# A change to a kernel

A Trainium2 kernel in raw Bass. Each change is traced through the code before it is run; then its result is given, and at the end why.

## The inputs

From the reference program:

~~~python
kernel_name = 'mk_flamingo_gated_d2_seqx_r8_944c7f'
~~~

The reference program's inputs, by name, type and shape:

~~~text
x: float32 [4, 256, 256]
ctx_2048: float32 [4, 256, 256]
mask_BxS2_ik0: int32 [4, 256]
g_xattn: float32 [2]
g_ffn: float32 [2]
L0_xattn_Wq: float32 [256, 256]
L0_xattn_bq: float32 [256]
L0_xattn_Wk: float32 [256, 256]
L0_xattn_bk: float32 [256]
L0_xattn_Wv: float32 [256, 256]
L0_xattn_bv: float32 [256]
L0_xattn_Wo: float32 [256, 256]
L0_xattn_bo: float32 [256]
L0_xattn_ln_gamma: float32 [256]
L0_xattn_ln_beta: float32 [256]
L0_xattn_residual_scale: float32 []
L0_ffn_W1: float32 [7, 256, 256]
L0_ffn_Wg: float32 [7, 256, 256]
L0_ffn_W2: float32 [7, 256, 256]
L0_ffn_Ws1: float32 [256, 256]
L0_ffn_Wsg: float32 [256, 256]
L0_ffn_Ws2: float32 [256, 256]
L0_ffn_gate_w: float32 [256, 7]
L0_ffn_gate_b: float32 [7]
L0_ffn_biases: float32 [7]
L1_xattn_Wi: float32 [768, 16]
L1_xattn_bi: float32 [16]
L1_xattn_Wf: float32 [768, 16]
L1_xattn_bf: float32 [16]
L1_xattn_ln_scale: float32 [256]
L1_ffn_w_gate: float32 [1024, 256]
L1_ffn_w_up: float32 [1024, 256]
L1_ffn_w_down: float32 [256, 1024]
~~~

## The kernel

This version passes the check below. Parts that the changes do not touch are left out, as marked.

~~~python
from contextlib import ExitStack
import numpy as np
import concourse.bass as bass
from concourse import mybir
P = 128
F32, F32R, BF16, U32, I32, F8 = (mybir.dt.float32, mybir.dt.float32r, mybir.dt.bfloat16, mybir.dt.uint32, mybir.dt.int32,
                                 mybir.dt.float8e4)
ALU = mybir.AluOpType
ACT = mybir.ActivationFunctionType
AX = mybir.AxisListType
K_TERM = (0, 0, 0, 1, 1, 1, 2, 2)
Q_TERM = (0, 1, 2, 0, 1, 2, 0, 1)
# ... lines 13 to 15 left out
ROOT_SEED, ROOT_C, ROOT_K = 0x5F370000, 2.989, 0.503195
# ... lines 17 to 19 left out
    def add(self, instruction):
        instruction.then_inc(self.sem, 1)
        self.n += 1
        return self.n
    def wait(self, n=None):
        self.engine.wait_ge(self.sem, self.n if n is None else n)
# ... lines 26 to 31 left out
def turned_by(*what):
    return 1 + max(TURNS.index(t) for t in what)
# ... lines 34 to 39 left out
tanh_steps = lambda w: sum(v // 2 not in SILU_STEPS for v in range(w + 1))
PE_WORK = dict(gate=1, up=1, out=1, score=1, values=1, cell_score=1, cell_values=1, gate_up=1, down=1)
def weave(main, side, keep=False):
    work = [sum(PE_WORK.get(name, 0) for name, _ in (m if isinstance(m, list) else [m])) for m in main]
    out, done, passed = [], 0, 0
    for m, w in zip(main, work):
        out.append(m)
        passed += w
        upto = len(side) * passed // (sum(work) or 1)
        out += side[done:upto]
        done = max(done, upto)
    out += side[done:]
# ... lines 52 to 54 left out
def step_order(NX):
    st = lambda name, *ix: [(name, i) for i in (ix or (0,))]
    plan = st("key_masks") + st("ln_in", 0) + st("turn", 0, 1, 2) + st("bias_turn") + st("project", 0) + st("turn", 3)
    plan += st("ln_out", 0) + st("project", 2) + st("turn", 4, 5) + st("mask_turn") + st("project", 1)
# ... lines 59 to 75 left out
    plan += st("ln_out", 1) + flat(attention(1)) + st("v_project", 1) + st("tanh")
# ... lines 77 to 81 left out
    plan += st("delta_in", 0) + second[0] + st("delta_out", 0) + second[1] + second[2] + st("ln_in", 2) + second[3] + st("ln_out", 2)
    plan += st("xt", 0) + second[4] + st("route", 0)
    def expert(k, mx=None):
        now = st("gate", 2 * k) + st("up", 2 * k)
        if SPLIT_FROM < k + 1 < 2 * NX:
            now += st("w_split", k + 1)
        if k:
            now += st("out", 2 * k - 2)
        if mx is not None and mx < 12:
            now += st("mx_quantise", mx)
# ... lines 92 to 101 left out
    plan += st("w_split", 3) + st("x_split", 0)
    chain = st("delta_in", 1) + st("delta_out", 1) + st("ln_in", 3) + st("ln_out", 3)
    plan += weave(expert(3, 0) + expert(4, 1) + expert(5, 2), chain)
    plan += weave(expert(6, 3), st("xt", 1) + st("route", 1)) + st("x_split", 1) + expert(7, 4)
    def cells(g, first=0, more=()):
        units = []
        for j in range(8):
# ... lines 109 to 114 left out
            if g > first:
                if j == 2:
                    u = st("cell_values", g - 1) + u + st("cell_values_copy", g - 1)
                if j == 5:
                    u = st("turn3", g - 1) + u + st("cell_normalise", g - 1)
            units.append(u + (more[j] if j < len(more) else []))
        return units
    def cells_end(g):
        return [st("cell_values", g) + st("cell_values_copy", g), st("turn3", g) + st("cell_normalise", g)]
    def prepare(n):
        return st("ln_in", 4 + n) + st("ln_out", 4 + n) + st("xt", 2 + n) + st("q_high", 2 * n, 2 * n + 1) \
            + st("gate_rows", n) + st("q_split", 2 * n) + st("gate_math", n) + st("q_split", 2 * n + 1)
    def finish(b):
        return [st("cell_in", b), st("cell_mid", b), st("cell_out", b), st("ln_in", 6 + b), st("ln_out", 6 + b)]
# ... lines 129 to 135 left out
    plan += st("out", 30, 31) + st("accumulate", 30, 31) + st("quantise", 0)
    line = [(2, 0), (3, 1), (4, 2), (5, None), (6, 3), (7, 4), (8, None), (9, 5), (10, 6), (11, 7)]
    def stage_d(j):
# ... lines 139 to 147 left out
        return [now("last", 4, True) + early, part(0), part(1) + late, now("quantise", 0) + now("down", 3, True)]
    ready = prepare(1)
    plan += ready[:2] + st("q_turn", 0) + st("quantise", 1) + flat(stage_d(0)[:3]) + ready[2:] + st("q_turn", 1) + flat(stage_d(0)[3:]) + st("turn_gates", 1)
# ... lines 151 to 158 left out
def flamingo_layers(nc, a, out):
    B, S, D = a["x"].shape
    NT = B * S // P
    KC = D // P
    H = 16
    HD = D // H
# ... lines 165 to 168 left out
    HALF = 512
    NH = B * S // HALF
    TH = HALF // P
    VS = HD + 1
    LN_EPS, CELL_EPS = 1e-5, 1e-6
    with ExitStack() as ctx_:
# ... lines 175 to 182 left out
        x = sb("x", [P, NT, D])
        ctx = sb("ctx", [P, NT, D])
        ctxT = sb("ctxT", [P, KC, NT * P])
        xnT = sb("xnT", [P, KC, NT * P])
        tok = sb("tok", [P, NT, D])
        wT = sb("wT", [P, 4, KC, D])
# ... lines 189 to 193 left out
        wexp = sb("wexp", [P, WR, 3, KC, D])
# ... lines 195 to 208 left out
        wdT = sb("wdT", [P, NI // P, D], BF16)
# ... lines 210 to 226 left out
        arows = sb("arows", [P, 4, D])
        bv, bo, lng, lnb = (arows[:, q, :] for q in range(4))
        lsc = sb("lsc", [P, D])
# ... lines 230 to 245 left out
        mv = sb("mv", [P, NT, 2])
        ve = sb("ve", [P, 8, TH])
        ri = sb("ri", [P, 8, TH])
        ru = sb("ru", [P, 2, TH])
        dve_ = sb("dve_", [P, 2, TH])
        dri = sb("dri", [P, 2, TH])
        lg = sb("lg", [P, 8, TH, NE])
        lgs = sb("lgs", [P, 6, TH])
        cmp_ = sb("cmp_", [P, 2, TH, NE, NE])
# ... lines 255 to 260 left out
        hst = lambda q, b: hstat[:, q, b, :]
# ... lines 262 to 269 left out
        q_batch = {0: 0, 1: 1, 5: 2, 8: 3}.get
        q_tile = {2: 0, 3: 1, 4: 2, 6: 3, 7: 4, 9: 5, 10: 6, 11: 7}.get
        NQ = NT + B
        q_wide = lambda k: 2 * D if q_tile(k) is None else NI
        def q_source(k):
            if q_tile(k) is not None:
                return inter[:, q_tile(k) % 2, :]
            return tok[:, 2 * q_batch(k):2 * q_batch(k) + 2, :].rearrange("p t d -> p (t d)")
        dexp_slot = lambda w: dexp[:, w % 2, :] if w < 32 or w % 4 < 2 else silu_sb[:, w % 2, 0:384]
        probs_r = sb_rounded("probs_r", [P, 2, HC, 2 * S], "probs")
        tok_r = sb_rounded("tok_r", [P, NT, D], "tok")
        parts_r = sb_rounded("parts_r", [P, KC, HALF], "parts")
        xnT_r = sb_rounded("xnT_r", [P, KC, NT * P], "xnT")
        wexp_r = sb_rounded("wexp_r", [P, WR, 3, KC, D], "wexp")
        w_high = [probs_r[:, q, :, 384:512] for q in range(2)]
        x_high = [tok_r[:, TH * n:TH * n + TH, :].rearrange("p i d -> p (i d)").rearrange("p (c t) -> p c t", c=KC)
                  for n in range(2)]
        x_low = [parts_r[:, :, :], xnT_r[:, :, HALF:2 * HALF]]
        bank = ctx_.enter_context(nc.psum_tensor("bank", [P, 8, 512], F32))
        part_dram = nc.dram_tensor("part_dram", (2, 4, 3, P, HALF), BF16, kind="Internal").ap()
        names = """ctx_loaded0 ctx_loaded1 x_loaded0 x_loaded1 qkb_loaded mask_loaded bv_loaded small_loaded late_loaded router_loaded gate_loaded
            idf_made idb_made vones_made consts_made gscaled tanh_done x_beta
            mask_copied later_made small_turned bias_placed mask_placed
            turned evacuated projected kmask_made key_rows0 key_rows1 query_rows0 query_rows1 v_projected v_placed
            normed xt_turned xt_evacuated ck_stored cq_stored
            scores_done exp_done clamp_done pv_done pv_copied t1_done ctx_normed t2_done t2_copied
            wo_done wo_biased
# ... lines 297 to 303 stand in the diff
        names += [f"{n}_loaded{i}" for n in ("wg", "w2") for i in range(WR)]
        names += [f"{n}_stacked{u}" for n in "kq" for u in range(4)]
        s = {n: sem(n) for n in names}
        block = ctx_.enter_context(nc.Block())
        tiles = lambda ap: ap.rearrange("b s d -> (b s) d").rearrange("(i p) d -> p i d", p=P)
        rows = lambda ap: ap.rearrange("(c p) d -> p c d", p=P)
        x_dram, ctx_dram, out_dram = tiles(a["x"]), tiles(a["ctx_2048"]), tiles(out)
        def stack_load(eng, dst, slot, which, unit, terms, signal):
            for g in range(8):
                src = part_dram[which, unit, terms[g]].rearrange("(j r) t -> r j t", r=16)
                eng.dma_start(dst[16 * g:16 * g + 16, slot, :, :], src).then_inc(signal, 16)
        def load_weight(eng, w):
            eng.dma_start(wraw[:, w, :, :], rows(a["L0_xattn_" + W_NAMES[w]])).then_inc(s[f"w_loaded{w}"], 16)
        def store_parts(eng, which, u, signal, count):
            eng.dma_start(part_dram[which, u].rearrange("a p t -> p a t"), parts[:, u, :, :]).then_inc(s[signal], 16)
            eng.wait_ge(s[signal], 16 * count)
        def score_probs(u):
            g, jj = u // 4, u % 4
            heads = probs[:, g % 2, :, :].rearrange("p (r a) t -> p a r t", a=2)
            return heads[:, jj % 2, 2 * (jj // 2):2 * (jj // 2) + 2, :]
        def group(g):
            return g // 4, g // 2 % 2, 2 * (g // 4) + g % 2, (g % 2) * S
        def cell_group(g):
            return g // 4, g % 2, g // 2, (g // 2 % 2) * S, 2 * (g // 4) + g % 2
        small_loads = [
            (rs[:, :], a["L0_xattn_residual_scale"].partition_broadcast(P)),
            (gates[:, 0:2], a["g_xattn"].partition_broadcast(P)), (gates[:, 2:4], a["g_ffn"].partition_broadcast(P)),
            (lng[:, :], a["L0_xattn_ln_gamma"].partition_broadcast(P)), (lnb[:, :], a["L0_xattn_ln_beta"].partition_broadcast(P)),
            (bo[:, :], a["L0_xattn_bo"].partition_broadcast(P)), (lsc[:, :], a["L1_xattn_ln_scale"].partition_broadcast(P)),
            (gb[:, :], a["L0_ffn_gate_b"].partition_broadcast(P)), (gbias[:, :], a["L0_ffn_biases"].partition_broadcast(P)),
        ]
        NSMALL = len(small_loads)
        NK = 2 * (NE + 1)
        NMX = 12
        plan = step_order(NE + 1)
        ln_order = [i for name, i in plan if name == "ln_out"]
        project_order = [i for name, i in plan if name == "project"]
        def projected_by(u):
            return project_order.index(u) + 1
        def ln_tiles(k):
            return range(TH * (k % 2), TH * (k % 2) + TH) if k < 6 else range(2 * (k - 6), 2 * (k - 6) + 2)
# ... lines 345 to 351 stand in the diff
            load_ctx(0)
            load_weight(sp, 0)
            load_weight(sp, 2)
            load_ctx(1)
            sp.dma_start(bv[:, :], a["L0_xattn_bv"].partition_broadcast(P)).then_inc(s["bv_loaded"], 16)
            for dst, src in small_loads[:3]:
                sp.dma_start(dst, src, allow_slow_non_contiguous=True).then_inc(s["small_loaded"], 16)
            for dst, src in small_loads[3:]:
                sp.dma_start(dst, src, allow_slow_non_contiguous=True).then_inc(s["late_loaded"], 16)
            sp.dma_start(gw[:, :, :], rows(a["L0_ffn_gate_w"])).then_inc(s["router_loaded"], 16)
            def load_expert(k, which):
                e = k % (NE + 1)
                for j in which:
                    src = a["L0_ffn_Ws" + "1g2"[j]] if e == 0 else a["L0_ffn_W" + "1g2"[j]][e - 1]
                    signal = s[f"w2_loaded{k % WR}" if j == 2 else f"wg_loaded{k % WR}"]
                    sp.dma_start(wexp[:, k % WR, j, :, :], rows(src)).then_inc(signal, 16)
            def load_mx(i):
                if i < 8:
                    src = a["L1_ffn_w_" + ("gate" if i < 4 else "up")].rearrange("(r p) d -> p r d", p=P)[:, 2 * (i % 4):2 * (i % 4) + 2, :]
# ... lines 371 to 389 left out
            def mx_quantise(i):
# ... lines 391 to 393 left out
            def q_split(u):
                sp.wait_ge(s[f"q_split{u % 2}"], u // 2 + 1)
                store_parts(sp, 0, u, "cq_stored", u + 1)
                if u >= 2:
                    sp.wait_ge(s["qk_done"], 8 * (u + 1))
# ... lines 399 to 405 left out
            def cell_values(g):
                if g in (2, 3):
                    sp.wait_ge(s["qk_done"], 8 * (g + 1))
# ... lines 409 to 413 left out
            steps = dict(up=up, out=out, mx_quantise=mx_quantise, q_split=q_split, ln_in=ln_in,
                         cell_values=cell_values, last=last)
            for name, i in plan:
                if name in steps:
                    steps[name](i)
            sp.wait_ge(s["out_stored"], 16 * NT)
        @block.gpsimd
        def _(gp):
# ... lines 422 to 428 left out
            for j, bb in enumerate(("bk", "bq")):
# ... lines 430 to 435 left out
            blocks = lambda ap: ap.unsqueeze(2).broadcast_to([P, ap.shape[1], 32])
            def mx_quantise(i):
# ... lines 438 to 441 left out
                seq.add(gp.tensor_tensor(y, y, grid, ALU.subtract))
# ... lines 443 to 446 left out
            def quantise(k):
# ... lines 448 to 459 left out
            gp.tensor_scalar(lsc[:, :], lsc[:, :], tg[:, 1:2], 1.0, ALU.mult, ALU.mult).then_inc(s["gscaled"], 1)
            seq.wait(k)
            gp.wait_ge(s["normed"], NT)
            for i in range(TH):
                gp.tensor_tensor(x[:, i, :], x[:, i, :], lnb[:, :], ALU.add).then_inc(s["x_beta"], 1)
            for i in range(TH, NT):
# ... lines 466 to 481 left out
            for b in range(B):
                for j, nm in enumerate(("bi", "bf")):
                    gp.dma_start(bif[32 * b:32 * b + H, j:j + 1], a["L1_xattn_" + nm].rearrange("(h o) -> h o", o=1)).then_inc(s["gate_loaded"], 16)
            for j, nm in enumerate(("Wi", "Wf")):
                for r in range(3):
                    gp.dma_start(wgi[:, r, :, j, :], a["L1_xattn_" + nm][r * D:(r + 1) * D, :].rearrange("(c p) h -> p c h", p=P)).then_inc(s["gate_loaded"], 16)
            gp.wait_ge(s["evacuated"], len(TURNS))
            gp.wait_ge(s["a_done"], 2)
            for u in range(4):
# ... lines 491 to 494 left out
                seq.add(gp.tensor_tensor(rest, src, parts[:, u, 0, :], ALU.subtract))
# ... lines 496 to 498 left out
                gp.tensor_tensor(parts[:, u, 2, :], rest, parts[:, u, 1, :], ALU.subtract).then_inc(s["kl1"], 1)
# ... lines 500 to 509 left out
            for i in range(NT):
                gp.tensor_scalar(vaug[:, i, 0:H * VS].rearrange("p (h v) -> p h v", v=VS)[:, :, 0:HD],
                                 ctx[:, i, :].rearrange("p (h v) -> p h v", v=HD), 1.0, 1.0, ALU.mult, ALU.mult).then_inc(s["ctx_v_placed"], 1)
            def w_split(k):
                gp.wait_ge(s["w_high_ready"], k - SPLIT_FROM + 1)
                raw = wexp[:, k % WR, 0:2, :, :].rearrange("p j c d -> p (j c d)").rearrange("p (q o) -> p q o", o=P)
                low = wexp_r[:, k % WR, 0:2, :, :].rearrange("p j c d -> p (j c d)").rearrange("p (q o) -> p q o", o=P)
                gp.tensor_tensor(low, raw, w_high[k % 2].bitcast(F32), ALU.subtract).then_inc(s["w_low_ready"], 1)
            def x_split(n):
                gp.wait_ge(s["x_high_ready"], n + 1)
                gp.wait_ge(s["logits_done"], n + 1)
                if n == 0:
                    gp.wait_ge(s["ck_stored"], 16 * 4)
                gp.tensor_tensor(x_low[n], xnT[:, :, HALF * n:HALF * n + HALF], x_high[n].bitcast(F32),
                                 ALU.subtract).then_inc(s["x_low_ready"], 1)
            def q_split(u):
                if u % 2 == 0:
                    return
                n, c = u // 2, u % 2
                gp.wait_ge(s["qh1"], u + 1)
                seq.add(gp.tensor_tensor(mt1, xnT[:, c, HALF * n:HALF * n + HALF], parts[:, u, 0, :], ALU.subtract))
                seq.wait()
# ... lines 532 to 542 stand in the diff
        @block.tensor
        def _(pe):
            read_by = {}
            def claim(b, reader, count):
                if b in read_by:
                    pe.wait_ge(*read_by[b])
                read_by[b] = (s[reader], count)
            def warm_up():
                pe.wait_ge(s["idb_made"], 1)
                for _ in range(8):
                    pe.matmul(bank[:, 6, :].rearrange("p (q t) -> p q t", q=4), identb[:, :],
                              identb[:, :].unsqueeze(1).broadcast_to([P, 4, P]), start=True, stop=True)
            def bias_turn(_):
                pe.wait_ge(s["qkb_loaded"], 32)
                claim(7, "bias_placed", 3)
                pe.transpose(bank[:, 7, 0:2 * KC], bias_rows, identf[0:2 * KC, 0:2 * KC]).then_inc(s["small_turned"], 1)
            def mask_turn(_):
                pe.wait_ge(s["mask_copied"], 1)
                claim(7, "mask_placed", 1)
                pe.transpose(bank[:, 7, 0:NT], mask_f, identf[0:NT, 0:NT]).then_inc(s["small_turned"], 1)
            def turn(f):
# ... lines 564 to 568 left out
                if kind == "ctx":
                    n, c = at
                    pe.wait_ge(s[f"ctx_loaded{n}"], 16)
                    blocks = [ctx[:, TH * n + q, P * c:P * c + P] for q in range(4)]
                elif kind == "x":
                    n, c = at
                    pe.wait_ge(s["normed"], normed_by(n))
                    blocks = [tok[:, TH * n + q, P * c:P * c + P] for q in range(4)]
# ... lines 577 to 580 left out
                for q, blk in enumerate(blocks):
# ... lines 582 to 593 left out
            def v_project(w):
                pe.wait_ge(s["evacuated"], turned_by(("w", 2), ("ctx", w // 2, 0), ("ctx", w // 2, 1)))
                claim(4 + w % 2, "v_placed", w + 1)
                for t in range(2):
                    for k in range(KC):
                        i = 2 * w + t
                        m = pe.matmul(bank[:, 4 + w % 2, D * t:D * t + D], ctxT[:, k, P * i:P * i + P], wT[:, 2, k, :],
# ... lines 601 to 641 left out
            def turn2(g):
# ... lines 643 to 645 left out
                for tt in range(2):
                    m = pe.transpose(bank[:, 7, P * tt:P * tt + P], tok[:, 2 * b + tt, P * c:P * c + P], identf[:, :])
                m.then_inc(s["t2_done"], 1)
            def wo(w):
# ... lines 650 to 653 left out
                for t in range(2):
                    for k in range(KC):
                        i = 2 * w + t
                        m = pe.matmul(bank[:, bk, D * t:D * t + D], xnT[:, k, P * i:P * i + P], wT[:, 3, k, :],
                                      start=(k == 0), stop=(k == KC - 1))
                m.then_inc(s["wo_done"], 1)
            def xt(u):
                use, n = 1 + u // 2, u % 2
                pe.wait_ge(s["normed"], normed_by(2 * use + n))
                for c in range(KC):
                    claim(XT_BANK[u] + c, "xt_evacuated", 2 * u + c + 1)
                    for q in range(4):
                        m = pe.transpose(bank[:, XT_BANK[u] + c, P * q:P * q + P], tok[:, 4 * n + q, P * c:P * c + P], identf[:, :])
                    m.then_inc(s["xt_turned"], 1)
            def route(n):
# ... lines 669 to 671 left out
                for t in range(TH):
                    for k in range(KC):
                        i = TH * n + t
# ... lines 675 to 677 left out
            def half_hidden(w, bk, reader, count, done):
# ... lines 679 to 681 left out
                for kk in range(KC):
# ... lines 683 to 689 left out
                    for q, (lhs, rhs) in enumerate(terms):
                        mm = pe.matmul(bank[:, bk, :], lhs, rhs, start=(kk == 0 and q == 0),
                                       stop=(kk == KC - 1 and q == len(terms) - 1))
                mm.then_inc(s[done], 1)
# ... lines 694 to 704 left out
            def out(o):
# ... lines 706 to 709 left out
                for t in range(2):
                    for m in range(2):
                        col = P * (2 * pair + t)
                        mm = pe.matmul(bank[:, 2 + pair, D * t:D * t + D], hid[k % 2][m][:, col:col + P],
# ... lines 714 to 733 left out
            def turn_gates(n):
# ... lines 735 to 738 left out
                for q, row in enumerate((2, 5)):
# ... lines 740 to 743 left out
            def cell_exponent(w):
# ... lines 745 to 747 left out
                claim(bk, "d_done", 2 * (w + 1))
                pe.wait_ge(s["mb_ready"], 3 * 2 * (n + 1))
                hot = sel[:, HC * c + j:HC * c + j + 1].broadcast_to([96, P])
# ... lines 751 to 753 left out
                pe.matmul(bank[:, bk, S:384], hot, mb[:, b, P:S], start=False, stop=True,
                          skip_group_check=True).then_inc(s["e_done"], 1)
            def cell_score(w):
# ... lines 757 to 759 left out
                claim(bk, "c_done", w + 1)
# ... lines 761 to 763 left out
                pe.matmul(bank[:, bk, S:384], krep[:, slot, j, col + P:col + S], qrep[:, slot, j, col + P:col + S],
                          start=True, stop=True).then_inc(s["qk_done"], 1)
            def cell_values(g):
                _, c, b, _, _ = cell_group(g)
                pe.wait_ge(s["c_done"], 8 * (g + 1))
                if g == 0:
                    pe.wait_ge(s["ctx_v_placed"], NT)
                claim(6, "pvc_copied", g + 1)
# ... lines 772 to 780 left out
                m.then_inc(s["pvc_done"], 1)
            def turn3(g):
                pe.wait_ge(s["pvc_copied"], g + 1)
                claim(7, "h_placed", g + 1)
                turn_heads(pvs[:, g % 2, :], s["t3_done"])
            def q_turn(k):
# ... lines 787 to 790 left out
                b = q_batch(k)
# ... lines 792 to 810 left out
            def down(i):
                pe.wait_ge(s["it_copied"], i + 1)
                claim(4 + i % 2, "x_final", i + 1)
                for k in range(8):
                    m = pe.matmul(bank[:, 4 + i % 2, 0:D], itT[:, i % 2, k, :], wdT[:, k, :], start=(k == 0), stop=(k == 7))
                m.then_inc(s["dn_done"], 1)
            warm_up()
            steps = dict(bias_turn=bias_turn, mask_turn=mask_turn, turn=turn, project=project, v_project=v_project, score=score, values=values, turn1=turn1, turn2=turn2,
# ... lines 819 to 821 left out
            for name, i in plan:
                if name in steps:
                    steps[name](i)
        @block.scalar
        def _(act):
# ... lines 827 to 839 left out
            def bias_turn(_):
                act.wait_ge(s["small_turned"], 1)
                act.wait_ge(s["kmask_made"], 2)
                for parity in range(2):
                    act.activation(bkm[:, parity, :], bank[:, 7, 0:KC], ACT.Copy, scale=kmask[:, parity:parity + 1]).then_inc(s["bias_placed"], 1)
                act.activation(bqk[:, :, :].rearrange("p j c -> p (j c)"), bank[:, 7, 0:2 * KC], ACT.Copy).then_inc(s["bias_placed"], 1)
            def project(u):
# ... lines 847 to 856 left out
                for parity in range(2):
                    act.activation(krows[:, parity, c, HALF * n:HALF * n + HALF], bank[:, PROJECT_BANK[u], :], ACT.Identity,
                                   bias=bkm[:, parity, c:c + 1], scale=kmask[:, parity:parity + 1]).then_inc(s[f"key_rows{c}"], 1)
# ... lines 860 to 862 left out
            def score(u):
# ... lines 864 to 870 left out
                act.activation(score_probs(u), bank[:, bk:bk + 2, :], ACT.Exp,
                               scale=1.0 / float(np.sqrt(HD))).then_inc(s["exp_done"], 1)
            def w_split(k):
# ... lines 874 to 880 left out
            def x_split(n):
# ... lines 882 to 889 left out
            def cell_values_copy(g):
                act.wait_ge(s["pvc_done"], g + 1)
                if g >= 2:
                    act.wait_ge(s["t3_done"], g - 1)
                act.activation(pvs[:, g % 2, :], bank[:, 6, :], ACT.Copy).then_inc(s["pvc_copied"], 1)
# ... lines 895 to 906 left out
            def gate(w):
# ... lines 908 to 911 left out
                act.activation(silu_sb[:, w % 2, :], bank[:, 0, :], ACT.Silu if direct else ACT.Tanh, scale=1.0 if direct else 0.5).then_inc(s["sigmoid_done"], 1)
# ... lines 913 to 930 left out
            def gate_rows(n):
                r = slice(64 * n, 64 * n + 64)
                act.wait_ge(s["gate_z"], n + 1)
                k = seq.add(act.activation(gtmp[r, 5, :], gtmp[r, 5, :], ACT.Exp, scale=-1.0))
                seq.wait(k)
                act.activation(gtmp[r, 5, :], gtmp[r, 5, :], ACT.Ln, bias=1.0).then_inc(s["gate_abs"], 1)
            def gate_math(n):
                r = slice(64 * n, 64 * n + 64)
                act.wait_ge(s["em_in"], n + 1)
                act.activation(gtmp[r, 5, :], gtmp[r, 1, :], ACT.Exp, scale=-1.0).then_inc(s["em_out"], 1)
# ... lines 941 to 943 left out
            def cell_exponent(w):
# ... lines 945 to 947 left out
                act.wait_ge(s["e_done"], w + 1)
                act.wait_ge(s["ge_copied"], n + 1)
                if w >= 2:
                    act.wait_ge(s["c_done"], w - 1 if w < 36 else w - 3)
                row = 32 * (b % 2) + HC * c + j
                act.activation(dexp_slot(w)[:, 0:S], bank[:, bk, 0:S], ACT.Exp,
                               bias=geT[:, n, 0, 0, row:row + 1]).then_inc(s["d_done"], 1)
                act.activation(dexp_slot(w)[:, S:384], bank[:, bk, S:384], ACT.Exp,
                               bias=geT[:, n, 0, 1, row:row + 1]).then_inc(s["d_done"], 1)
            def cell_in(n):
                act.wait_ge(s["h_centred"], n + 1)
                act.activation(mt[:, n % 2, :], tok[:, 2 * n:2 * n + 2, :].rearrange("p t d -> p (t d)"), ACT.Square).then_inc(s["h_squared"], 1)
            def q_turn(k):
                act.wait_ge(s["q_turned"], k + 1)
                b = q_batch(k)
                if b is not None:
                    act.activation(xqT[:, :, S * b:S * b + S], bank[:, 6, 0:S].bitcast(BF16).rearrange("p (c t) -> p c t", c=2),
                                   ACT.Copy).then_inc(s["xqt_copied"], 1)
                    return
                i = q_tile(k)
                if i >= 2:
                    act.wait_ge(s["dn_done"], i - 1)
                act.activation(itT[:, i % 2, :, :].rearrange("p k t -> p (k t)"), bank[:, 6 + i % 2, :].bitcast(BF16),
                               ACT.Copy).then_inc(s["it_copied"], 1)
            def gate_up(y):
                act.wait_ge(s["gu_done"], y + 1)
                if y >= 2:
                    act.wait_ge(s["inter_ready"], y - 1)
                act.activation(sil2[:, y % 2, :], bank[:, 2 * (y % 2), :], ACT.Silu).then_inc(s["sil_done"], 1)
            steps = dict(turn=turn, project=project, tanh=tanh, score=score, values_copy=values_copy, turn2_copy=turn2_copy,
                         bias_turn=bias_turn, cell_values_copy=cell_values_copy, w_split=w_split, x_split=x_split, xt=xt, route=route,
                         gate=gate, mx_turn=mx_turn, q_high=q_high, gate_rows=gate_rows, gate_math=gate_math,
                         turn_gates=turn_gates, cell_exponent=cell_exponent, cell_in=cell_in, q_turn=q_turn, gate_up=gate_up)
            for name, i in plan:
                if name in steps:
                    steps[name](i)
# ... lines 984 to 990 stand in the diff
                seq.add(v.tensor_tensor(g, w, y, ALU.mult))
                seq.wait()
                seq.add(v.tensor_tensor(u, g, y, ALU.mult))
                seq.wait()
                seq.add(v.scalar_tensor_tensor(g, u, ROOT_C, g, ALU.subtract, ALU.mult))
                seq.add(v.scalar_tensor_tensor(y, u, ROOT_C, y, ALU.subtract, ALU.mult))
                seq.wait()
                seq.add(v.tensor_tensor(u, g, y, ALU.mult))
                seq.wait()
# ... lines 1000 to 1012 stand in the diff
                seq.wait(m)
                for i in tiles:
# ... lines 1015 to 1029 stand in the diff
                if u not in (1, 2, 3):
                    return
                v.wait_ge(s["bias_placed"], 3)
                v.wait_ge(s["projected"], projected_by(u))
                src = bank[:, PROJECT_BANK[u], :]
                if u % 2 == 1:
                    v.tensor_scalar(qrows[:, c, HALF * n:HALF * n + HALF], src, bqk[:, 1, c:c + 1], None,
                                    ALU.add).then_inc(s["query_rows0"], 1)
                    return
                for parity in range(2):
                    v.tensor_scalar(krows[:, parity, 1, HALF * n:HALF * n + HALF], src, bqk[:, 0, 1:2], kmask[:, parity:parity + 1],
                                    ALU.add, ALU.mult).then_inc(s["key_rows1"], 1)
            def key_masks(_):
                v.wait_ge(s["idf_made"], 1)
                strips = identf[:, :].rearrange("p (r a d) -> p a r d", a=2, d=HD)
                for parity in range(2):
                    v.tensor_reduce(kmask[:, parity:parity + 1], strips[:, parity, :, :], AX.XY, ALU.add).then_inc(s["kmask_made"], 1)
                v.wait_ge(s["kmask_made"], 2)
            def mask_turn(_):
                v.wait_ge(s["mask_loaded"], 16)
# ... lines 1050 to 1055 left out
            def v_project(w):
# ... lines 1057 to 1060 left out
                v.tensor_tensor(vaug[:, 2 * w:2 * w + 2, 0:H * VS].rearrange("p t (h v) -> p t h v", v=VS)[:, :, :, 0:HD],
                                bank[:, 4 + w % 2, :].rearrange("p (t h v) -> p t h v", t=2, v=HD),
                                bv[:, :].rearrange("p (h v) -> p h v", v=HD).unsqueeze(1).broadcast_to([P, 2, H, HD]),
# ... lines 1064 to 1080 left out
            def normalise(g):
# ... lines 1082 to 1084 left out
                k = seq.add(v.tensor_scalar(rsum[:, 0, :].rearrange("p (t h) -> p t h", t=2), t[:, :, :, HD], 1.0 + 1e-8, None, ALU.mult))
# ... lines 1086 to 1088 left out
                dst = tok[:, 2 * b:2 * b + 2, P * c:P * c + P].rearrange("p t (h v) -> p t h v", v=HD)
                v.tensor_tensor(dst, t[:, :, :, 0:HD],
                                rsum[:, 1, :].rearrange("p (t h) -> p t h", t=2).unsqueeze(3).broadcast_to([P, 2, HC, HD]),
                                ALU.mult).then_inc(s["ctx_normed"], 1)
            def wo(w):
# ... lines 1094 to 1096 left out
                v.tensor_tensor(tok[:, 2 * w:2 * w + 2, :], bank[:, 4 + w % 2, :].rearrange("p (t d) -> p t d", t=2),
                                bo[:, :].unsqueeze(1).broadcast_to([P, 2, D]), ALU.add).then_inc(s["wo_biased"], 1)
            def delta_in(n):
                i0 = TH * n
                v.wait_ge(s["wo_biased"], 2 * n + 2)
                for i in range(i0, i0 + TH):
                    seq.add(v.bn_stats(st[:, i, :], tok[:, i, :]))
                seq.wait()
                for i in range(i0, i0 + TH):
                    seq.add(v.bn_aggr(mv[:, i, :], st[:, i, :]))
                seq.wait()
                seq.add(v.tensor_scalar(dve_[:, n, :], mv[:, i0:i0 + TH, 1], rs2[:, 1:2], LN_EPS, ALU.mult, ALU.add))
                inverse_root(dri[:, n, :], dve_[:, n, :], ru[:, 0, :], ru[:, 1, :])
                seq.wait()
                seq.add(v.tensor_scalar(dri[:, n, :], dri[:, n, :], rs2[:, 0:1], None, ALU.mult))
            def delta_out(n):
                i0 = TH * n
                seq.wait()
                v.wait_ge(s["gscaled"], 2)
                v.wait_ge(s["x_beta"], i0 + TH)
                for i in range(i0, i0 + TH):
                    seq.add(v.scalar_tensor_tensor(tok[:, i, :], tok[:, i, :], mv[:, i, 0:1], lng[:, :], ALU.subtract, ALU.mult))
                seq.wait()
                for i in range(i0, i0 + TH):
                    seq.add(v.scalar_tensor_tensor(x[:, i, :], tok[:, i, :], dri[:, n, i - i0:i - i0 + 1], x[:, i, :], ALU.mult, ALU.add))
                seq.wait()
            def route(n):
                bc = lambda ap: ap.unsqueeze(2).broadcast_to([P, TH, NE])
# ... lines 1125 to 1127 left out
                v.tensor_tensor(lgt, bank[:, XT_BANK[n], 0:8 * TH].rearrange("p (t e) -> p t e", e=8)[:, :, 0:NE],
                                gb[:, :].unsqueeze(1).broadcast_to([P, TH, NE]), ALU.add).then_inc(s["logits_read"], 1)
# ... lines 1130 to 1132 left out
                v.tensor_tensor(lg[:, 0, :, :], lgt, bc(lgs[:, 0, :]), ALU.subtract).then_inc(s["rexp_in"], 1)
# ... lines 1134 to 1140 left out
                seq.add(v.tensor_tensor(lg[:, 4, :, :], lg[:, 3, :, :], gbias[:, :].unsqueeze(1).broadcast_to([P, TH, NE]), ALU.add))
                seq.wait()
                mine = lg[:, 4, :, :].unsqueeze(3).broadcast_to([P, TH, NE, NE])
                other = lg[:, 4, :, :].unsqueeze(2).broadcast_to([P, TH, NE, NE])
# ... lines 1145 to 1147 left out
                seq.add(v.tensor_tensor(cmp_[:, 1, :, :, :], cmp_[:, 1, :, :, :], later[:, :, :].unsqueeze(1).broadcast_to([P, TH, NE, NE]), ALU.mult))
# ... lines 1149 to 1163 left out
                i0 = TH * n
                seq.add(v.tensor_tensor(cw[:, i0:i0 + TH, 1:NE + 1], lg[:, 7, :, :], bc(lgs[:, 5, :]), ALU.mult))
                seq.add(v.tensor_scalar(cw[:, i0:i0 + TH, 0:1], lg[:, 6, :, 0:1], 0.0, tgh[:, :], ALU.mult, ALU.add))
# ... lines 1167 to 1180 left out
            def accumulate(o):
# ... lines 1182 to 1184 left out
                for t in range(2):
                    i = TH * n + 2 * pair + t
                    if e >= 1:
                        v.wait_ge(s["x2_acc"], TH * (k - 1) + 2 * pair + t + 1)
                    v.scalar_tensor_tensor(x[:, i, :], bank[:, 2 + pair, D * t:D * t + D], cw[:, i, e:e + 1], x[:, i, :],
                                           ALU.mult, ALU.add).then_inc(s["x2_acc"], 1)
            b3 = lambda ap: ap.rearrange("p (b e) -> p b e", e=32)
            blocks = lambda ap: ap.unsqueeze(2).broadcast_to([P, ap.shape[1], 32])
# ... lines 1193 to 1197 left out
            def mx_quantise(i):
# ... lines 1199 to 1216 left out
            def q_split(u):
# ... lines 1218 to 1221 left out
                seq.add(v.tensor_tensor(mt2, xnT[:, c, HALF * n:HALF * n + HALF], parts[:, u, 0, :], ALU.subtract))
# ... lines 1223 to 1225 left out
                v.tensor_tensor(parts[:, u, 2, :], mt2, parts[:, u, 1, :], ALU.subtract).then_inc(s["q_split0"], 1)
# ... lines 1227 to 1235 left out
            def gate_math(n):
# ... lines 1237 to 1240 left out
                seq.add(v.tensor_tensor_scan(row(3), row(4), row(5), 0.0, ALU.add, ALU.subtract))
                seq.wait()
                seq.add(v.tensor_tensor(row(2), row(1), row(3), ALU.subtract))
# ... lines 1244 to 1249 left out
                seq.add(v.scalar_tensor_tensor(row(4), row(0), -1.0, npart[r, 0, :], ALU.mult, ALU.subtract))
# ... lines 1251 to 1253 left out
                seq.add(v.tensor_tensor(npart[r, 2, :], row(4), npart[r, 1, :], ALU.subtract))
# ... lines 1255 to 1258 left out
            def cell_score(w):
                g, j = w // 8, w % 8
                v.wait_ge(s["qk_done"], w + 1)
                v.wait_ge(s["d_done"], 2 * (w + 1))
                if w == 0:
                    v.wait_ge(s["pv_done"], 8)
                if g >= 2 and j == 0:
                    v.wait_ge(s["pvc_done"], g - 1)
                v.scalar_tensor_tensor(probs[:, g % 2, j, 0:384], bank[:, cell_bank(w)[1], 0:384], 1.0 / float(np.sqrt(HD)),
                                       dexp_slot(w), ALU.mult, ALU.mult).then_inc(s["c_done"], 1)
            def cell_normalise(g):
                n, c, b, _, _ = cell_group(g)
                v.wait_ge(s["t3_done"], g + 1)
                v.wait_ge(s["ge_copied"], n + 1)
                v.wait_ge(s["xt_turned"], 4 + 2 * n + 2)
                t = bank[:, 7, :].rearrange("p (t h v) -> p t h v", t=2, v=32)
                row = 32 * (b % 2) + HC * c
                r2 = lambda q: rsum[:, q, :].rearrange("p (t h) -> p t h", t=2)
                seq.add(v.scalar_tensor_tensor(r2(0), t[:, :, :, HD], -1.0, geT[:, n, 1, :, row:row + HC], ALU.mult, ALU.max))
                seq.wait()
                seq.add(v.tensor_tensor(r2(0), t[:, :, :, HD], r2(0), ALU.max))
                seq.wait()
                seq.add(v.tensor_scalar(r2(0), r2(0), CELL_EPS, None, ALU.add))
                seq.wait()
                seq.add(v.reciprocal(rsum[:, 1, :], rsum[:, 0, :]))
                seq.wait()
                dst = tok[:, 2 * b:2 * b + 2, P * c:P * c + P].rearrange("p t (h v) -> p t h v", v=HD)
                v.tensor_tensor(dst, t[:, :, :, 0:HD], r2(1).unsqueeze(3).broadcast_to([P, 2, HC, HD]), ALU.mult).then_inc(s["h_placed"], 1)
            def cell_in(b):
                v.wait_ge(s["h_placed"], 2 * (b + 1))
# ... lines 1289 to 1317 stand in the diff
                    v.wait_ge(s["mx_quant"], NMX)
                if k >= 2:
                    v.wait_ge(s["q_ready"], k - 1)
                block_top(src, mam[:, 0:wide // 32], row(0))
                seq.add(v.tensor_scalar(row(1), row(0), 2.0 ** -120, None, ALU.max))
                seq.wait()
                seq.add(v.tensor_scalar(row(2).bitcast(I32), row(1).bitcast(I32), -1.0, float(0x7F000000 - (4 << 23)),
                                        ALU.mult, ALU.add))
                seq.add(v.tensor_scalar(row(3), row(1), 16.0, None, ALU.mult))
                seq.wait()
                seq.add(v.tensor_tensor(b3(q_tmp[:, 0:wide]), b3(src), blocks(row(2)), ALU.mult))
                seq.wait()
                lim = 7.5 / 64
                v.tensor_scalar(q8[:, b, 0:wide], q_tmp[:, 0:wide], lim, -lim, ALU.min, ALU.max, saturate=False).then_inc(s["q_rounded"], 1)
                if k == NQ - 1:
                    v.wait_ge(s["q_rounded"], k + 1)
                    v.wait_ge(s["q_turned"], k - 1)
                    v.tensor_tensor(b3(q_out[:, b, :]), b3(q8[:, b, :]), blocks(bl[:, b, 3, :]), ALU.mult).then_inc(s["last_q_ready"], 1)
            def product(y):
                i, hf = y // 2, y % 2
                v.wait_ge(s["sil_done"], y + 1)
                v.tensor_tensor(inter[:, i % 2, 512 * hf:512 * hf + 512], bank[:, 2 * hf + 1, :], sil2[:, hf, :],
                                ALU.mult).then_inc(s["inter_ready"], 1)
            def last(i):
                v.wait_ge(s["dn_done"], i + 1)
                v.scalar_tensor_tensor(x[:, i, :], bank[:, 4 + i % 2, 0:D], tg[:, 3:4], x[:, i, :], ALU.mult, ALU.add).then_inc(s["x_final"], 1)
            steps = dict(key_masks=key_masks, mask_turn=mask_turn, ln_in=ln_in, ln_out=ln_out, project=project, v_project=v_project, tanh=tanh, score=score,
# ... lines 1345 to 1351 stand in the diff
                    steps[name](i)
_INS = ['x', 'ctx_2048', 'mask_BxS2_ik0', 'g_xattn', 'g_ffn', 'L0_xattn_Wq', 'L0_xattn_bq', 'L0_xattn_Wk', 'L0_xattn_bk',
        'L0_xattn_Wv', 'L0_xattn_bv', 'L0_xattn_Wo', 'L0_xattn_bo', 'L0_xattn_ln_gamma', 'L0_xattn_ln_beta',
        'L0_xattn_residual_scale', 'L0_ffn_W1', 'L0_ffn_Wg', 'L0_ffn_W2', 'L0_ffn_Ws1', 'L0_ffn_Wsg', 'L0_ffn_Ws2',
        'L0_ffn_gate_w', 'L0_ffn_gate_b', 'L0_ffn_biases', 'L1_xattn_Wi', 'L1_xattn_bi', 'L1_xattn_Wf', 'L1_xattn_bf',
        'L1_xattn_ln_scale', 'L1_ffn_w_gate', 'L1_ffn_w_up', 'L1_ffn_w_down']
def kernel(**inputs):
    import concourse.bacc as bacc
    from concourse.bass_utils import run_bass_kernel_spmd
    nc = bacc.Bacc("TRN2", target_bir_lowering=False, num_devices=1)
    arrays, aps = {}, {}
    for name in _INS:
        arr = np.ascontiguousarray(inputs[name])
        if arr.ndim == 0:
            arr = arr.reshape(1)
        arrays["in_" + name] = arr
        aps[name] = nc.dram_tensor("in_" + name, arr.shape, mybir.dt.from_np(arr.dtype), kind="ExternalInput").ap()
    out = nc.dram_tensor("out_x", arrays["in_x"].shape, F32, kind="ExternalOutput").ap()
    flamingo_layers(nc, aps, out)
    return run_bass_kernel_spmd(nc, [arrays], core_ids=[0]).results[0]["out_x"]
~~~

## The check

Each version is built for the chip and then run in the instruction-level simulator with its race detector on. The run must end, and the outputs must be finite and agree with the reference within bounds. A version can fail by a data race, a semaphore race, a deadlock, NaN or inf, wrong values, a read of memory that it has not written, or a refusal by the build. The simulator fills memory that was never written with NaN and refuses most reads of bytes that still belong to an earlier tile.

## Change 1, to the kernel above

~~~diff
--- before.py
+++ after.py
@@ -297,7 +297,7 @@
             logits_done logits_read rexp_in rexp_out a_done b_done w_high_ready w_low_ready x_high_ready x_low_ready sigmoid_done silu_ready h_ready o_done x2_acc
             mx_quant mx_turned mx_evac kl1 qh1 q_split0 q_split1 ctx_v_placed
             gates_done gate_z gate_abs gate_rows_ready em_in em_out ge_turned ge_copied mb_ready
-            e_done d_done qk_done c_done pvc_done pvc_copied t3_done h_placed h_centred h_squared h_scaled
+            e_done d_done qk_done c_done pvc_done pvc_copied t3_done h_placed h_mean h_centred h_squared h_scaled h_root h_added x_root x_normed
             mx_scaled q_rounded q_ready last_q_ready q_turned xqt_copied gu_done sil_done inter_ready it_copied dn_done x_final out_stored
             v_seq a_seq g_seq""".split()
         names += [f"w_loaded{i}" for i in range(4)] + [f"mx_loaded{i}" for i in range(2)]
@@ -345,7 +345,7 @@
         def ln_stat(ap, k):
             return ap[:, k, :] if k < 6 else ap[:, 6 + (k - 6) // 2, 2 * (k % 2):2 * (k % 2) + 2]
         def normed_by(k):
-            return sum(len(ln_tiles(q)) for q in ln_order[:ln_order.index(k) + 1])
+            return TH * ([q for q in ln_order if q < 6].index(k) + 1)
         @block.sync
         def _(sp):
             load_ctx = lambda n: sp.dma_start(ctx[:, 4 * n:4 * n + 4, :], ctx_dram[:, 4 * n:4 * n + 4, :]).then_inc(s[f"ctx_loaded{n}"], 16)
@@ -532,11 +532,31 @@
                 seq.add(gp.tensor_scalar(parts[:, u, 1, :], mt1, 1.0, 1.0, ALU.mult, ALU.mult))
                 seq.wait()
                 gp.tensor_tensor(parts[:, u, 2, :], mt1, parts[:, u, 1, :], ALU.subtract).then_inc(s["q_split1"], 1)
-            def cell_in(n):
-                gp.wait_ge(s["h_squared"], n + 1)
-                h = tok[:, 2 * n:2 * n + 2, :]
-                gp.tensor_tensor(h, h, lsc[:, :].unsqueeze(1).broadcast_to([P, 2, D]), ALU.mult).then_inc(s["h_scaled"], 1)
-            steps = dict(w_split=w_split, x_split=x_split, mx_quantise=mx_quantise, q_split=q_split, cell_in=cell_in, quantise=quantise)
+            state = lambda b: tok[:, 2 * b:2 * b + 2, :]
+            heads = lambda b: state(b).rearrange("p t (h v) -> p (t h) v", v=HD)
+            def cell_in(b):
+                gp.wait_ge(s["h_mean"], b + 1)
+                gp.tensor_tensor(heads(b), heads(b), hst(1, b).unsqueeze(2).broadcast_to([P, 32, HD]),
+                                 ALU.subtract).then_inc(s["h_centred"], 1)
+            def cell_mid(b):
+                gp.wait_ge(s["h_squared"], b + 1)
+                gp.tensor_tensor(state(b), state(b), lsc[:, :].unsqueeze(1).broadcast_to([P, 2, D]), ALU.mult).then_inc(s["h_scaled"], 1)
+            def cell_out(b):
+                gp.wait_ge(s["h_root"], b + 1)
+                gp.wait_ge(s["h_scaled"], b + 1)
+                seq.add(gp.tensor_tensor(heads(b), heads(b), hst(4, b).unsqueeze(2).broadcast_to([P, 32, HD]), ALU.mult))
+                seq.wait()
+                xb = x[:, 2 * b:2 * b + 2, :]
+                gp.tensor_tensor(xb, xb, state(b), ALU.add).then_inc(s["h_added"], 1)
+            def ln_out(k):
+                if k < 6:
+                    return
+                gp.wait_ge(s["x_root"], k - 5)
+                for q, i in enumerate(ln_tiles(k)):
+                    m = gp.tensor_scalar(tok[:, i, :], x[:, i, :], mv[:, i, 0:1], ln_stat(ri, k)[:, q:q + 1], ALU.subtract, ALU.mult)
+                m.then_inc(s["x_normed"], 1)
+            steps = dict(w_split=w_split, x_split=x_split, mx_quantise=mx_quantise, q_split=q_split, cell_in=cell_in, cell_mid=cell_mid,
+                         cell_out=cell_out, ln_out=ln_out, quantise=quantise)
             for name, i in plan:
                 if name in steps:
                     steps[name](i)
@@ -984,7 +1004,7 @@
         @block.vector
         def _(v):
             seq = Count(v, s["v_seq"])
-            def inverse_root(y, w, u, g):
+            def inverse_root(y, w, u, g, done=None):
                 seq.wait()
                 seq.add(v.tensor_scalar(y.bitcast(I32), w.bitcast(I32), -0.5, float(ROOT_SEED), ALU.mult, ALU.add))
                 seq.wait()
@@ -1000,13 +1020,16 @@
                 seq.add(v.scalar_tensor_tensor(g, u, 10.0 / (3.0 * ROOT_K ** 2), u, ALU.subtract, ALU.mult))
                 seq.add(v.tensor_scalar(y, y, -0.375 * ROOT_K ** 5, None, ALU.mult))
                 seq.wait()
-                seq.add(v.scalar_tensor_tensor(y, g, 5.0 / ROOT_K ** 4, y, ALU.add, ALU.mult))
+                m = v.scalar_tensor_tensor(y, g, 5.0 / ROOT_K ** 4, y, ALU.add, ALU.mult)
+                m.then_inc(s[done], 1) if done else seq.add(m)
             def ln_in(k):
                 use, n = k // 2, k % 2
                 if use == 0:
                     v.wait_ge(s[f"x_loaded{n}"], 16)
                 elif use == 2:
                     v.wait_ge(s["x2_acc"], TH * (NE + 1) * (n + 1))
+                elif use >= 3:
+                    v.wait_ge(s["h_added"], k - 5)
                 tiles = ln_tiles(k)
                 for i in tiles:
                     m = seq.add(v.bn_stats(st[:, i, :], x[:, i, :]))
@@ -1015,15 +1038,18 @@
                     m = seq.add(v.bn_aggr(mv[:, i, :], st[:, i, :]))
                 seq.wait(m)
                 seq.add(v.tensor_scalar(ln_stat(ve, k), mv[:, tiles.start:tiles.stop, 1], LN_EPS, None, ALU.add))
-                inverse_root(ln_stat(ri, k), ln_stat(ve, k), ru[:, 0, 0:len(tiles)], ru[:, 1, 0:len(tiles)])
+                inverse_root(ln_stat(ri, k), ln_stat(ve, k), ru[:, 0, 0:len(tiles)], ru[:, 1, 0:len(tiles)],
+                             "x_root" if k >= 6 else None)
             def ln_out(k):
                 use, n = k // 2, k % 2
+                if use >= 3:
+                    return
                 if use == 2:
                     v.wait_ge(s["xt_turned"], 2 * n + 2)
-                scale = ln_stat(ri, k)
-                seq.wait()
-                for q, i in enumerate(ln_tiles(k)):
-                    v.tensor_scalar(tok[:, i, :], x[:, i, :], mv[:, i, 0:1], scale[:, q:q + 1], ALU.subtract,
+                i0 = TH * n
+                seq.wait()
+                for i in ln_tiles(k):
+                    v.tensor_scalar(tok[:, i, :], x[:, i, :], mv[:, i, 0:1], ri[:, k, i - i0:i - i0 + 1], ALU.subtract,
                                     ALU.mult).then_inc(s["normed"], 1)
             def project(u):
                 n, c = u // 4, u // 2 % 2
@@ -1289,29 +1315,18 @@
                 h3 = tok[:, 2 * b:2 * b + 2, :].rearrange("p t (h v) -> p (t h) v", v=HD)
                 seq.add(v.tensor_reduce(hst(0, b), h3, AX.X, ALU.add))
                 seq.wait()
-                seq.add(v.tensor_scalar(hst(1, b), hst(0, b), 1.0 / HD, None, ALU.mult))
-                seq.wait()
-                v.tensor_tensor(h3, h3, hst(1, b).unsqueeze(2).broadcast_to([P, 32, HD]), ALU.subtract).then_inc(s["h_centred"], 1)
+                v.tensor_scalar(hst(1, b), hst(0, b), 1.0 / HD, None, ALU.mult).then_inc(s["h_mean"], 1)
             def cell_mid(b):
                 v.wait_ge(s["h_squared"], b + 1)
                 seq.add(v.tensor_reduce(hst(2, b), mt[:, b % 2, :].rearrange("p (h v) -> p h v", v=HD), AX.X, ALU.add))
                 seq.wait()
                 seq.add(v.tensor_scalar(hst(3, b), hst(2, b), 1.0 / HD, CELL_EPS, ALU.mult, ALU.add))
-                inverse_root(hst(4, b), hst(3, b), hst(5, b), hst(0, b))
-            def cell_out(b):
-                v.wait_ge(s["h_scaled"], b + 1)
-                seq.wait()
-                h = tok[:, 2 * b:2 * b + 2, :]
-                h3 = h.rearrange("p t (h v) -> p (t h) v", v=HD)
-                seq.add(v.tensor_tensor(h3, h3, hst(4, b).unsqueeze(2).broadcast_to([P, 32, HD]), ALU.mult))
-                seq.wait()
-                seq.add(v.tensor_tensor(x[:, 2 * b:2 * b + 2, :], x[:, 2 * b:2 * b + 2, :], h, ALU.add))
-                seq.wait()
+                inverse_root(hst(4, b), hst(3, b), hst(5, b), hst(0, b), "h_root")
             def quantise(k):
                 src, b, wide = q_source(k), k % 2, q_wide(k)
                 row = lambda q: bl[:, b, q, 0:wide // 32]
                 if q_tile(k) is None:
-                    v.wait_ge(s["normed"], normed_by(6 + q_batch(k)))
+                    v.wait_ge(s["x_normed"], q_batch(k) + 1)
                 else:
                     v.wait_ge(s["inter_ready"], 2 * (q_tile(k) + 1))
                 if k == 0:
@@ -1345,7 +1360,7 @@
                          normalise=normalise, wo=wo, delta_in=delta_in,
                          delta_out=delta_out, route=route, up=up, accumulate=accumulate, mx_quantise=mx_quantise, mx_grids=mx_grids,
                          q_split=q_split, gate_rows=gate_rows, gate_math=gate_math, cell_score=cell_score,
-                         cell_normalise=cell_normalise, cell_in=cell_in, cell_mid=cell_mid, cell_out=cell_out,
+                         cell_normalise=cell_normalise, cell_in=cell_in, cell_mid=cell_mid,
                          quantise=quantise, product=product, last=last)
             for name, i in plan:
                 if name in steps:
~~~

### Trace

1. Hunks in order.
 - Names: adds `h_mean`, `h_root`, `h_added`, `x_root`, `x_normed`.
 - `normed_by`: counts only LayerNorms with index under 6.
 - Pool: `cell_in` becomes the mean subtraction, the old scale becomes `cell_mid`, and `cell_out` and `ln_out` (k >= 6) are new. They touch `tok`, `x`, `hstat`, `mv`, `ri`.
 - Vector `inverse_root`: optional `done` semaphore on its last instruction.
 - Vector `ln_in`: waits for `h_added` at use >= 3 and signals `x_root` for k >= 6.
 - Vector `ln_out`: returns at use >= 3; its scale index is rewritten.
 - Vector `cell_in`, `cell_mid`: signal `h_mean` and `h_root`. `cell_out` is removed.
 - Vector `quantise`: waits for `x_normed`. The step dict loses `cell_out`.

2. Names and counts. Five semaphores are added; the printed names plus the per-slot ones stay under the 256 on the core, of which some are reserved. `h_mean`, `h_root` and `x_root` are raised by Vector alone; `h_centred`, `h_scaled`, `h_added` and `x_normed` by Pool alone. Each has one instruction per batch, so values run 1, 2, 3, 4.

3. Does `normed` still match its waits? The weights `wT` take [D, D] over KC chunks; two 256-column outputs fill a bank, so D = 256, KC = 2, TH = 512/128 = 4. Vector now raises `normed` four times for each k in 0..5. The filtered order gives 4 for k = 0, 8 for k = 1, and 24 for k = 5. Printed users are `turn` (k = 0, 1) and `xt(u)`: u = 0 gives k = 2, u = 3 gives k = 5. None asks for k >= 6, and the one that did, in `quantise`, is replaced. The Pool prologue wait for NT = 8 is met by k = 0 and 1. Hidden uses cannot be judged. The counts agree.

4. `ln_out` index on Vector. For k < 6, `ln_stat(ri, k)` was `ri[:, k, :]`, column q. The new `i - i0` with `i0 = TH * n` gives 0..3 for both halves: k = 5, i = 4..7, columns 0..3. Identical values.

5. `cell_in`, b = 0. Vector waits `h_placed` >= 2, reduces into `hst(0, 0)`, waits its sequence, writes `hst(1, 0)` and raises `h_mean` to 1. Pool waits 1, subtracts in place on `tok[:, 0:2]`, raises `h_centred` to 1. ScalarE waits 1, squares into `mt[:, 0]`, raises `h_squared`. Could the subtraction overtake the reduction's read? The mean instruction is behind `seq.wait()`, so the reduction is complete at `h_mean`. For b = 3 all thresholds are 4.

6. Does `mt` reuse survive? ScalarE at n = 2 overwrites `mt[:, 0]`, which Vector `cell_mid(0)` reads. The old order came from Vector raising `h_centred`; the new chain is Vector `h_mean` = 3, then Pool `h_centred` = 3. Vector's program order still puts `cell_mid(0)`, with its sequence wait after the reduction, before `cell_in(2)` whenever the plan does, and the plan is unchanged. Any use of `mt1` or `mt2` as parts of `mt` keeps its Vector order too, while Pool only gains waits.

7. `cell_mid` and `cell_out`. Pool's multiplication by `lsc` waits `h_squared`, which follows both the subtraction and the square's read. Vector `cell_mid(b)` runs the root on `hst(3..5, b)` and `hst(0, b)`; the mean's earlier read of `hst(0, b)` completed before `h_squared`. The final write to `hst(4, b)` raises `h_root`. Pool then waits `h_root` and its own `h_scaled`, multiplies, executes `seq.wait()`, and adds into `x`. The Trainium skill's GPSIMD page warns that consecutive Pool instructions need a semaphore for data crossing cores; here partitions coincide, and the dependent pairs are waited anyway.

8. Who touched `x[:, 2b:2b+2]` before Pool's addition? Most recently, Vector's accumulation, `ln_in(4+n)` and `ln_out(4+n)`. `xt` waits on `normed` for that half and `cell_normalise` waits `xt_turned` before `h_placed`, so all lie behind `h_root`. The read and write are ordered.

9. `ln_in(k)`, k = 6: `h_added` >= 1; k = 9: >= 4. Statistics go to tiles 0..1 and 6..7, distinct per k. The last root instruction raises `x_root` without `seq`. Does a later root clobber `ru` while it is read? Vector is strict FIFO on the PSUM page. The next root is preceded by bn_stats, bn_aggr and sequence waits on instructions issued after the unsequenced one, so `ru` writes come behind its finish. `mv` was waited earlier through `seq.wait(m)`, so `x_root` covers it as well.

10. Pool `ln_out(6)`: waits `x_root` >= 1, reads `x`, `mv[:, i, 0:1]`, `ri[:, 6, q]`, writes `tok[:, 0]`, `tok[:, 1]`; only the second raises `x_normed`. Is tile 0 covered? The GPSIMD page has each core start N+1 after finishing its share of N, and completion needs all eight cores, so completion of the second includes the first. For k = 7 the columns are 2..3 of row 6; for k = 9, row 7 columns 2..3: never overwritten by another k. Old readers of `tok` (the addition to `x`) precede `h_added`, thus `x_root`. Both scalar pointers are fp32 [P, 1] in SBUF; no operand is in PSUM. Subtraction already runs on Pool as a `tensor_tensor`, and its `tensor_scalar` already takes a pointer.

11. `quantise`: batches 0, 1, 2, 3 at k = 0, 1, 5, 8 wait `x_normed` 1, 2, 3, 4. `finish(b)` emits `ln_out` 6+b, so the counts line up if batches finish in order, as the passing order of `normed` also required.

12. Later write of `x` by `last(i)`: it waits `dn_done`, reached through `down`, `it_copied`, the inter quantise, gate and up on `xqT`, and the batch quantise behind `x_normed`. Pool's read of `x` is therefore finished.

13. Can Pool's new in-order waits close a cycle? Every engine walks the same plan. `cell_in` goes Vector, Pool, ScalarE; `cell_mid` waits that; `cell_out` waits Vector's `cell_mid`; `ln_in` waits `cell_out`; `ln_out` waits `ln_in`. Each of these edges points to the same or an earlier step, with no return inside a step. Vector has no step left calling the removed `cell_out`.

14. Weighing. Arithmetic is the same operations in the same order. The riskiest new access is Vector reading both `tok` tiles in `quantise` on a signal carried by the second instruction only, closed by `m.then_inc(s["x_normed"], 1)` with in-order cores. The remaining risk is a left-out wait on `normed`. The forecast is a pass.

Verdict before the run: it passes the check (chance of passing: 84 in 100).

### Result

The version passed the check.

## Why change 1 passed

A near version deadlocked:

~~~text
DeadlockException: Deadlock detected!
simulate(): machine quiescent with 17 timeline(s) still parked — deadlock:
  core 0 I-227: parked on SemWait { wait: SyncWait { sync_type: semaphore, id: 169, ant_name: Some("q_split0"), wait_mode: sem_ge_imm, wait_value: Some(2), wait_reg: None }, receive_overhead_ns: 0 }
  core 0 I-2563: parked on SemWait { wait: SyncWait { sync_type: semaphore, id: 133, ant_name: Some("normed"), wait_mode: sem_ge_imm, wait_value: Some(28), wait_reg: None }, receive_overhead_ns: 12 }
[cut]
~~~

From that version to this one:

~~~diff
--- before.py
+++ after.py
@@ -346,5 +346,5 @@
             return ap[:, k, :] if k < 6 else ap[:, 6 + (k - 6) // 2, 2 * (k % 2):2 * (k % 2) + 2]
         def normed_by(k):
-            return sum(len(ln_tiles(q)) for q in ln_order[:ln_order.index(k) + 1])
+            return TH * ([q for q in ln_order if q < 6].index(k) + 1)
         @block.sync
         def _(sp):
~~~

The easiest place to break is the meaning of `normed`. Vector's `ln_out` now returns at `use >= 3`, so only k = 0 to 5 raise it, four tiles each, and it can never exceed 24. TensorE still waits on it in `xt(u)`, and `xt(3)` asks for `normed_by(5)`.

The near version kept the sum over every entry of `ln_order`. Its message shows a wait for `normed` at 28. That equals 24 plus two batch LayerNorms of two tiles each, so two entries with k >= 6 (likely 6 and 7) stand before k = 5. Those four increments no longer exist, so the wait never ends. The parked `q_split0` wait for 2 belongs to u = 2, whose step follows `xt(3)` in `prepare(1)`; it is likely a consequence.

The line `return TH * ([q for q in ln_order if q < 6].index(k) + 1)` counts only the LayerNorms that still signal, and gives 24. The kernel before the change was safe with the old sum, because its `ln_out` raised `normed` for k >= 6 too. The batch LayerNorms now signal `x_normed`, on which `quantise` waits with `q_batch(k) + 1`.

The deciding rule comes from the code: a threshold must not count more increments than are still issued. The message confirms it.

On a chip. No chip run of this version is shown, and a pass in the simulator leaves that open.

The trace in hindsight. The forecast was right. Step 3 decided it: it recounted `normed` after the batch LayerNorms left it, got 24 for k = 5, and found no printed wait for k >= 6. It did not work out the 28 that the old sum would give.

Step 5 is false in "For b = 3 all thresholds are 4": Vector's `h_placed` wait is 2 * (3 + 1) = 8, while `h_mean`, `h_centred` and `h_squared` are at 4.

Step 11 is false in "as the passing order of `normed` also required": the old `normed_by` summed over `ln_order` up to the entry's own place, so it fitted any batch order, while `q_batch(k) + 1` needs the batches in order. Step 11 assumed that order where part of the plan is left out, and step 12 rested on left-out lines of `gate_up` on TensorE. The pass settles, for the simulator, step 3's doubt about hidden `normed` waits and step 11's about order.

To carry over. When a producer of a shared counting semaphore moves to a new semaphore, recompute every remaining threshold of the old one, helper sums over the plan included, against the increments still issued, above all where the moved steps come before a remaining one in plan order.
